# A change to a kernel

A Trainium2 kernel in raw Bass. Each change is traced through the code before it is run; then its result is given, and at the end why.

## The inputs

From the reference program:

~~~python
kernel_name = 'mk_cond_seq_d2_seqx_r4_11c476'
~~~

The reference program's inputs, by name, type and shape:

~~~text
x: float32 [64, 64, 256]
cond_1024: float32 [64, 256]
mask_BxSxSx11_ik0: int32 [64, 64, 64, 11]
L0_cond_W_self: float32 [256, 512]
L0_cond_b_self: float32 [256]
L0_cond_w_bias: float32 [11]
L0_cond_b_bias: float32 []
L0_cond_Wq: float32 [2, 256, 256]
L0_cond_bq: float32 [2, 256]
L0_cond_Wk: float32 [2, 256, 256]
L0_cond_bk: float32 [2, 256]
L0_cond_Wout: float32 [2, 16, 16, 256]
L0_cond_bout: float32 [2, 256]
L1_cond_Wqkv: float32 [256, 768]
L1_cond_bqkv: float32 [768]
L1_cond_Wproj: float32 [256, 256]
L1_cond_bproj: float32 [256]
L1_cond_W1: float32 [256, 1024]
L1_cond_b1: float32 [1024]
L1_cond_W2: float32 [1024, 256]
L1_cond_b2: float32 [256]
L1_cond_Wt: float32 [256, 1536]
L1_cond_bt: float32 [1536]
L1_cond_g1: float32 [256]
L1_cond_be1: float32 [256]
L1_cond_g2: float32 [256]
L1_cond_be2: float32 [256]
~~~

## The kernel

This version passes the check below. Parts that the changes do not touch are left out, as marked.

~~~python
from contextlib import ExitStack
import numpy as np
import concourse.bass as bass
import concourse.mybir as mybir
F32 = mybir.dt.float32
F32R = mybir.dt.float32r
I32 = mybir.dt.int32
ALU = mybir.AluOpType
ACT = mybir.ActivationFunctionType
AX = mybir.AxisListType
NB = 64
N = 64
# ... lines 13 to 17 left out
NG = NB // GB
# ... lines 19 to 32 left out
def build(nc, xT, x, adj, condT, wSx_in, wSq_in, wL0, wT, wA, wM1, wM2, vecs, rows, ident_in, out):
# ... lines 34 to 39 left out
    with ctx:
        def sem(name):
            return ctx.enter_context(nc.semaphore(name))
        def sems(name, n):
            return [sem(f"{name}{i}") for i in range(n)]
# ... lines 45 to 119 left out
        wm2 = wms[:, 2048:4096].rearrange("p (j n) -> p j n", j=8)
        Xw = X[:, :, :].rearrange("p t f -> p (t f)")
        wt = Xw[:, 5120:8192].rearrange("p (j n) -> p j n", j=2)
        wSq = Xw[:, 4608:5120].rearrange("p (j n) -> p j n", j=2)
        cT = Xw[:, 4352:4480].rearrange("p (j b) -> p j b", j=2)
        cE = Xw[:, 4480:4608].rearrange("p (j b) -> p j b", j=2)
        rowB = Xw[0:64, 3328:4352]
        gS = Xw[0:64, 2304:3328]
        qS = Xw[0:64, 2048:2304]
        TP = Xw[:, 1536:2048].rearrange("p (c b) -> p c b", c=8)
        boT = Xw[:, 1024:1536]
        qbs = Xw[:, 0:1024].rearrange("p (g i f) -> p g i f", g=2, i=2)
        d_c, d_sq, d_sx, d_vec, d_gk, d_gv, d_gq, d_id, d_t, d_rows, d_qbm, d_gm, d_out = (
            sem(n) for n in ("d_c", "d_sq", "d_sx", "d_vec", "d_gk", "d_gv", "d_gq", "d_id", "d_t", "d_rows",
                             "d_qbm", "d_gm", "d_out"))
        d_ad = sem("d_ad")
        d_q, d_m1, d_m2 = (sems(n, 4) for n in ("d_q", "d_m1", "d_m2"))
        d_qb = sem("d_qb")
        d_x, d_xt, d_kd0, d_kd1, d_gt, d_gtm = (
            sems(n, k) for n, k in (("d_x", 3), ("d_xt", 2), ("d_kd0", 2), ("d_kd1", 2),
                                    ("d_gt", 2), ("d_gtm", 2)))
        s_qbm, s_qd, s_mod, s_gatem, s_self, s_tsf, s_K, s_V, s_Q, s_S, s_T, s_O = (
            sem(n) for n in ("s_qbm", "s_qd", "s_mod", "s_gatem", "s_self", "s_tsf", "s_K", "s_V", "s_Q", "s_S", "s_T", "s_O"))
        s_th, s_K1, s_Q1, s_V1, s_S1, s_T1, s_O1, s_R1, s_pj, s_m1, s_m2 = (
            sem(n) for n in ("s_th", "s_K1", "s_Q1", "s_V1", "s_S1", "s_T1", "s_O1", "s_R1", "s_pj", "s_m1", "s_m2"))
        s_warm, s_setup, s_wql, s_bo, s_si, s_silu, s_tp, s_ab, s_gs, s_qs = (
            sem(n) for n in ("s_warm", "s_setup", "s_wql", "s_bo", "s_si", "s_silu", "s_tp", "s_ab", "s_gs", "s_qs"))
        s_nz, s_sf, s_l2, s_l3, s_l4, s_bias, s_sb, s_mx, s_kr, s_rec, s_o, s_x1 = (
            sem(n) for n in ("s_nz", "s_sf", "s_l2", "s_l3", "s_l4", "s_bias", "s_sb", "s_mx", "s_kr", "s_rec", "s_o",
                             "s_x1"))
        s_bs, s_ba, s_be, s_xn, s_k1, s_m1x, s_d1, s_rc1, s_o1, s_y, s_gh, s_gl, s_y2 = (
            sem(n) for n in ("s_bs", "s_ba", "s_be", "s_xn", "s_k1", "s_m1x", "s_d1", "s_rc1", "s_o1", "s_y", "s_gh",
                             "s_gl", "s_y2"))
        s_ce, s_q4, s_wqh, s_adf, s_sfT, s_v0, s_q0, s_p, s_pt, s_wah, s_w1h, s_w2h = (
            sem(n) for n in ("s_ce", "s_q4", "s_wqh", "s_adf", "s_sfT", "s_v0", "s_q0", "s_p", "s_pt", "s_wah", "s_w1h", "s_w2h"))
        s_v1d = sem("s_v1d")
        s_hf, s_q1, s_v1, s_e1, s_pt1, s_ot, s_g = (
            sem(n) for n in ("s_hf", "s_q1", "s_v1", "s_e1", "s_pt1", "s_ot", "s_g"))
        s_half, s_sfh, s_sfl, s_zk, s_zv, s_vo, s_zk1, s_zv1, s_vo1, s_l1, s_sub, s_oa, s_us, s_u, s_wal, s_w1l, s_w2l = (
            sem(n) for n in ("s_half", "s_sfh", "s_sfl", "s_zk", "s_zv", "s_vo", "s_zk1", "s_zv1", "s_vo1", "s_l1", "s_sub", "s_oa", "s_us",
                             "s_u", "s_wal", "s_w1l", "s_w2l"))
        s_pw, s_hh, s_hl, s_xb, s_x2, s_oh, s_ol, s_xb2, s_x3 = (
            sem(n) for n in ("s_pw", "s_hh", "s_hl", "s_xb", "s_x2", "s_oh", "s_ol", "s_xb2", "s_x3"))
        def v(name, c=0, w=1):
            a = VEC[name][0] + c
            return vec[:, a:a + w]
        def spread(ap, n):
            return ap.unsqueeze(len(ap.shape)).to_broadcast([*ap.shape, n])
        xTv = xT.rearrange("(c p) t -> p c t", p=128)
        xv = x.rearrange("(t p) f -> p t f", p=128)
        outv = out.rearrange("(t p) f -> p t f", p=128)
        adjv = adj.rearrange("(i p) c -> p i c", p=128)
        block = ctx.enter_context(nc.Block())
        def values_bank(g):
            return 2 if g == NG - 1 else 3
        def outputs_bank(g, i, r):
            return 2 * r if g == NG - 1 and i else 4 + 2 * i + r
        def turned_outputs_bank(g):
            return 2 if g == NG - 2 else 1
        def projection_bank(g):
            return 3 if g in (NG - 4, NG - 3) else 0
        def bank(g, q):
            return (q if q < 2 else 2 + q) if g == 0 else 4 + (q + 2) % 4
        @block.sync
        def _(e):
            def load_x(g):
                e.dma_start(xs[g % 3][:, :, :], xTv[:, :, g * GT:(g + 1) * GT]).then_inc(d_x[g % 3], 16)
            def load_adj(g):
                e.dma_start(ad[:, :, :], adjv[:, 2 * g:2 * g + 2, :]).then_inc(d_ad, 16)
            def load_query(g):
                q4 = qb_mem[g * GB:(g + 1) * GB, :].rearrange("(i b) f -> b i f", b=2)
                for b in range(2):
                    e.dma_start(qbt[64 * b:64 * b + 64, :, :], q4[b].unsqueeze(0).to_broadcast([64, 2, 256])
                                ).then_inc(d_qb, 16)
            def load_gate(g):
                q4 = gate_mem[g * GB:(g + 1) * GB, 0:512].rearrange("(i b) f -> b i f", b=2)
                for b in range(2):
                    e.dma_start(gt[g % 2][64 * b:64 * b + 64, :, :], q4[b].unsqueeze(0).to_broadcast([64, 2, 512])
                                ).then_inc(d_gt[g % 2], 16)
            def load_gate_mlp(g):
                q4 = gate_mem[g * GB:(g + 1) * GB, 512:1024].rearrange("(i b) f -> b i f", b=2)
                for b in range(2):
                    e.dma_start(gtm[g % 2][64 * b:64 * b + 64, :, :], q4[b].unsqueeze(0).to_broadcast([64, 2, 512])
                                ).then_inc(d_gtm[g % 2], 16)
# ... lines 204 to 222 left out
                    e.wait_ge(s_adf, s)
                    load_adj(s)
                if 1 <= s <= NG:
                    g = s - 1
                    e.wait_ge(s_kr, g // 2 + 1)
                    if g >= 2:
                        e.wait_ge(s_S, 2 * (g - 1))
                    if g < 2:
                        e.wait_ge(s_zk, 2)
                    for k in range(8):
                        e.dma_start(Kd0[g % 2][16 * k:16 * k + 16, :, :, 20 * (k % 4):20 * (k % 4) + 20].rearrange(
                            "p c b m -> p (c b) m"), Kr[16 * k:16 * k + 16, g % 2, :, :].rearrange(
                                "p c (b m) -> p (c b) m", m=M)).then_inc(d_kd0[g % 2], 16)
                if s == 1:
                    e.wait_ge(s_adf, 1)
                    load_adj(1)
                if 3 <= s < 7:
                    k = s - 3
                    if k == 0:
                        e.wait_ge(s_wql, 1)
                    e.dma_start(wAs[:, :, k * 256:(k + 1) * 256], wA[:, :, k * 256:(k + 1) * 256]).then_inc(d_q[k], 16)
                if s == 3:
                    e.wait_ge(s_gs, 2)
                    e.dma_start(gate_mem, gS).then_inc(d_gm, 16)
                if s == 5:
                    e.wait_ge(d_gm, 16)
            def scatter(g):
                e.wait_ge(s_k1, g + 1)
                if g == 0:
                    e.wait_ge(s_zk1, 2)
                if g >= 2:
                    e.wait_ge(s_S1, 2 * (g - 1))
                for k in range(8):
                    e.dma_start(Kd1[g % 2][16 * k:16 * k + 16, :, :, 64 * (k % 2):64 * (k % 2) + 64].rearrange(
# ... lines 257 to 262 stand in the diff
                    e.wait_ge(s_x1, NT)
                    load_gate(0)
                    load_gate(1)
                if 3 <= s < 7:
                    k = s - 3
                    e.dma_start(wm1[:, :, k * 256:(k + 1) * 256], wM1[:, :, k * 256:(k + 1) * 256]).then_inc(d_m1[k], 16)
# ... lines 269 to 280 stand in the diff
                    load_gate_mlp(s - 1)
                store(s - 2)
            e.dma_start(cT, condT.rearrange("(c p) b -> p c b", p=128)).then_inc(d_c, 16)
            e.dma_start(wSq, wSq_in).then_inc(d_sq, 16)
            load_x(0)
            e.dma_start(wSx[:, :, :], wSx_in).then_inc(d_sx, 16)
            e.dma_start(vec[:, :], vecs).then_inc(d_vec, 16)
            e.dma_start(ident[:, :], ident_in).then_inc(d_id, 16)
            load_x(1)
            e.dma_start(wG[:, :, 0:512], wL0[:, :, 512:1024]).then_inc(d_gk, 16)
            e.dma_start(wG[:, :, 512:1024], wL0[:, :, 1024:1536]).then_inc(d_gv, 16)
# ... lines 292 to 300 stand in the diff
            e.dma_start(boT, rows[1:3, :].rearrange("k f -> (k f)").unsqueeze(0).to_broadcast([128, 512])
                        ).then_inc(d_rows, 16)
            e.wait_ge(d_qbm, 16)
            load_query(2)
            for s in range(NG + 2):
                gat(s)
            scatter(0)
            for s in range(1, NG + 3):
                att(s)
            for g in range(2):
                e.wait_ge(s_x3, 2 * g + 2)
                load_gate_mlp(g + 2)
                store(g)
            store(2)
            for s in range(5, NG + 2):
                mlp(s)
            e.wait_ge(d_out, 16 * NT)
        @block.tensor
        def _(e):
            def turn(out, x):
                return e.transpose(out, x, ident[:, :])
            def product(out, weights, acts, n):
                for j in range(n):
                    for p, q in TERMS:
                        last = e.matmul(out, weights(p, j), acts(q, j), start=j == 0 and p + q == 0,
                                        stop=j == n - 1 and p == 1)
                return last
            def features(g, i):
                if i == 0:
                    e.wait_ge(d_x[g % 3], 16 * (g // 3 + 1))
                    if g == 0:
                        e.wait_ge(d_sx, 16)
                if g == 1:
                    e.wait_ge(s_sf, i + 1)
                elif g:
# ... lines 336 to 390 left out
            def queries(g, d):
# ... lines 392 to 396 left out
                elif g < NG - 1:
# ... lines 398 to 423 left out
                                             Kd0[g % 2][64 * r:64 * r + 64, 2 * d + c, 2 * i + b, :], start=True, stop=True)
                a.then_inc(s_S, 1)
            def weights_turned(g, i):
                e.wait_ge(s_p, 2 * g + i + 1)
                if i:
                    e.wait_ge(s_pt, 4 * g + 2)
                elif g:
                    e.wait_ge(s_o, 2 * g)
                p = t0[i][:, :, :, :].rearrange("p k h m -> p (k h m)")
                for r in range(2):
                    for c in range(4):
                        k = 4 * r + c
                        a = turn(PS[:, 6 + r, c * 128:(c + 1) * 128], p[:, k * 128:(k + 1) * 128])
                    a.then_inc(s_T, 1)
            def outputs(g, i):
                e.wait_ge(s_pt, 2 * (2 * g + i + 1))
                e.wait_ge(s_v0, g + 1)
                if g == 0:
                    e.wait_ge(s_vo, 4)
                if i == 0:
                    e.wait_ge(s_sb, 2 * g + 2)
                elif g == NG - 1:
                    e.wait_ge(s_k1, 2)
                    e.wait_ge(s_v1, 1)
                for r in range(2):
                    for c in range(4):
                        for b in range(2):
                            a = e.matmul(PS[64 * b:64 * b + 64, outputs_bank(g, i, r), c * VE:(c + 1) * VE],
                                         PT0[i][:, r, c * 128 + 64 * b:c * 128 + 64 * b + 64],
                                         Vd0[g % 2][:, 2 * i + b, 4 * r + c, :], start=True, stop=True)
                a.then_inc(s_O, 1)
            def modulation():
                e.wait_ge(d_t, 16)
# ... lines 457 to 462 stand in the diff
                a.then_inc(s_mod, 1)
                for k, m in enumerate((2, 5)):
                    for j in range(2):
                        a = e.matmul(PS[0:64, 5, k * 256:(k + 1) * 256], cE[:, j, :], wt[:, j, m * 256:(m + 1) * 256],
                                     start=j == 0, stop=j == 1)
                a.then_inc(s_gatem, 1)
            def gat(s):
                a = s - 2
                if s < NG:
                    features(s, 0)
                    features(s, 1)
                if s == 1:
                    all_query_parts()
                if s == NG:
                    values(s - 1)
                if 0 <= a < NG:
                    scores(a, 0)
                if 1 <= a <= NG:
                    outputs(a - 1, 1)
                if s % 2:
                    turn_features(s)
                if 1 <= s < NG:
                    values(s - 1)
                if s % 2:
                    keys(s)
                if 0 <= a < NG:
                    scores(a, 1)
                if 1 <= s <= NG:
                    queries(s - 1, 0)
                if s % 2 == 0 and s < NG:
                    turn_features(s)
                if s == NG:
                    queries(s - 1, 1)
# ... lines 496 to 499 left out
                if s == NG:
                    turn_norm(1)
# ... lines 502 to 506 left out
            def turn_norm(n):
                e.wait_ge(s_xn, 2 * n + 2)
                if n:
                    e.wait_ge(s_hf, n)
                    if n == NG + 2:
                        e.wait_ge(s_y, NG - 2)
                else:
                    e.wait_ge(s_v0, NG - 1)
                for i in range(2):
                    for c in range(2):
                        a = turn(PS[:, 3, c * GT + i * 128:c * GT + (i + 1) * 128], xn[n % 2][:, i, c * 128:(c + 1) * 128])
                a.then_inc(s_th, 1)
# ... lines 519 to 536 left out
            def keys1(g):
                e.wait_ge(s_hl, g + 1)
                if g == 0:
                    e.wait_ge(s_wal, 4)
                    e.wait_ge(s_q0, 2 * NG - 1)
                elif g >= 5:
                    e.wait_ge(s_y, g - 4)
                else:
                    e.wait_ge(s_k1, g)
                    if g == 2:
                        e.wait_ge(s_o, NT)
                for c in range(2):
                    a = product(PS[:, 0, c * GT:(c + 1) * GT],
                                lambda p, j: wAr[:, p, j, 256 + c * 128:256 + (c + 1) * 128],
                                lambda p, j: h[g % 2][:, p, j, :], 2)
                a.then_inc(s_K1, 1)
            def queries1(g):
                e.wait_ge(s_hl, g + 1)
                if g >= 3:
                    e.wait_ge(s_ot, g - 2)
                elif g:
                    e.wait_ge(s_q1, g)
                else:
                    e.wait_ge(s_q0, 2 * NG)
                for c in range(2):
                    a = product(PS[:, 1, c * GT:(c + 1) * GT], lambda p, j: wAr[:, p, j, c * 128:(c + 1) * 128],
                                lambda p, j: h[g % 2][:, p, j, :], 2)
                a.then_inc(s_Q1, 1)
            def values1(g):
                if g == 0:
                    e.wait_ge(s_v0, NG)
                elif g >= 2:
                    e.wait_ge(s_o1, 2 * (g - 1))
                else:
                    e.wait_ge(s_v1, 1)
                    e.wait_ge(s_o, NT)
                for i in range(2):
                    a = product(PS[:, 2, i * 256:(i + 1) * 256], lambda p, j: h[g % 2][:, p, j, i * 128:(i + 1) * 128],
                                lambda q, j: wAr[:, q, j, 768:1024], 2)
                a.then_inc(s_V1, 1)
            def weights_turned1(g, i):
                t = 2 * g + i
                e.wait_ge(s_e1, t + 1)
                if i == 0:
                    e.wait_ge(s_d1, t + 2)
                p = E1[i][:, :, :].rearrange("p h k -> p (h k)")
                for k in range(8):
                    a = turn(PS[:, 4 + 2 * i + k // 4, k % 4 * 128:(k % 4 + 1) * 128], p[:, k * 128:(k + 1) * 128])
                a.then_inc(s_T1, 1)
            def outputs1(g, i):
                t = 2 * g + i
# ... lines 588 to 595 stand in the diff
                    e.wait_ge(s_ot, NG - 1)
                for p in range(8):
                    for q in range(4):
                        a = e.matmul(PS[32 * q:32 * q + 32, 2, 34 * p:34 * p + 34], PT1[i][:, p, 32 * q:32 * q + 32],
                                     Vd1[g % 2][:, 2 * i + q // 2, p, :], start=True, stop=True)
                a.then_inc(s_O1, 1)
            def turn_outputs(g):
                e.wait_ge(s_o1, 2 * g + 2)
                if g < NG - 2:
                    e.wait_ge(s_q1, g + 3)
                elif g == NG - 1:
                    e.wait_ge(s_g, 4)
                for i in range(2):
                    for c in range(2):
                        a = turn(PS[:, turned_outputs_bank(g), c * GT + i * 128:c * GT + (i + 1) * 128], o1[i][:, c * 128:(c + 1) * 128])
                a.then_inc(s_R1, 1)
            def projection(g):
                e.wait_ge(s_ol, g + 1)
                if g < NG - 4:
                    e.wait_ge(s_k1, g + 5)
                elif g == NG - 4:
                    e.wait_ge(s_hf, NG + 2)
                elif g == NG - 3:
                    e.wait_ge(s_y, g)
                elif g == NG - 2:
                    e.wait_ge(s_g, 2)
                else:
                    e.wait_ge(s_y2, 1)
                for i in range(2):
                    for j in range(2):
                        for p, q in TERMS:
                            a = e.matmul(PS[:, projection_bank(g), i * 256:(i + 1) * 256], oT[:, q, j, i * 128:(i + 1) * 128],
                                         wAr[:, p, j, 512:768], start=j == 0 and p + q == 0, stop=j == 1 and p == 1)
                a.then_inc(s_pj, 1)
            def att(s):
# ... lines 631 to 648 stand in the diff
                    values1(s - 1)
                if a >= 2:
                    projection(a - 2)
                turn_outputs(a - 1)
            def hidden(g, q):
                if q == 0:
                    e.wait_ge(s_hl, NG + g + 1)
                    if g == 0:
                        e.wait_ge(s_w1l, 4)
                k = bank(g, q)
                if g:
                    if g == 1 and q < 2:
                        e.wait_ge(s_pt1, NT)
                    else:
                        e.wait_ge(s_g, 8 * (g - 1) + 2 * q + 2)
                elif q == 0:
                    e.wait_ge(s_y, NG - 4)
                elif q == 1:
                    e.wait_ge(s_ot, NG - 2)
                else:
                    e.wait_ge(s_pt1, NT - 1)
                for c in range(2):
                    m = 2 * q + c
                    a = product(PS[:, k, c * GT:(c + 1) * GT], lambda p, j: w1r[:, p, j, m * 128:(m + 1) * 128],
                                lambda p, j: h[g % 2][:, p, j, :], 2)
                a.then_inc(s_m1, 1)
            def second(g, i):
                if g == 0:
                    e.wait_ge(s_w2l, 4)
                e.wait_ge(s_gl, 4 * (g + 1))
                if g < 2 and i == 0:
                    e.wait_ge(s_y, NG - 1 + g)
                elif g < 1:
# ... lines 682 to 688 left out
                a.then_inc(s_m2, 1)
            def mlp(s):
                if s < NG:
                    turn_norm(NG + s)
                for k in range(2):
                    if 1 <= s <= NG:
                        hidden(s - 1, 2 * k)
                        hidden(s - 1, 2 * k + 1)
                    if s >= 2:
                        second(s - 2, k)
            zeros = t0[0][:, 0, 0:4, :].rearrange("p h m -> p (h m)")
            e.wait_ge(s_warm, 1)
            for k in range(6):
                e.matmul(PS[:, 7, 0:128], zeros, zeros, start=True, stop=True)
            e.wait_ge(d_c, 16)
            e.wait_ge(d_sq, 16)
            query_parts(0)
            features(0, 0)
            features(0, 1)
            query_parts(1)
            turn_features(0)
            for s in range(1, NG):
                gat(s)
            turn_norm(0)
            gat(NG)
            keys1(0)
            queries1(0)
            scores(NG - 1, 0)
            turn_norm(2)
            values1(0)
            outputs(NG - 2, 1)
            scores(NG - 1, 1)
            weights_turned(NG - 1, 0)
# ... lines 722 to 737 stand in the diff
            outputs1(NG - 2, 0)
            hidden(0, 1)
            scores1(NG - 1, 1)
            outputs1(NG - 2, 1)
            projection(NG - 3)
            weights_turned1(NG - 1, 0)
            weights_turned1(NG - 1, 1)
            turn_outputs(NG - 2)
            hidden(0, 2)
            hidden(0, 3)
            outputs1(NG - 1, 0)
            hidden(1, 0)
            outputs1(NG - 1, 1)
            hidden(1, 1)
            turn_norm(NG + 2)
            hidden(1, 2)
            projection(NG - 2)
            hidden(1, 3)
            turn_outputs(NG - 1)
            second(0, 0)
            turn_norm(NG + 3)
            second(0, 1)
            hidden(2, 0)
            hidden(2, 1)
            projection(NG - 1)
            hidden(2, 2)
            second(1, 0)
            hidden(2, 3)
            second(1, 1)
            turn_norm(NG + 4)
            hidden(3, 0)
            hidden(3, 1)
            second(2, 0)
# ... lines 771 to 776 left out
        def _(e):
            def features(g, i):
# ... lines 779 to 783 left out
                elif i == 0:
# ... lines 785 to 943 left out
            def statistics(n):
                g = n % NG
                for i in range(2):
                    if n < NG:
                        e.wait_ge(s_x1, 2 * g + i + 1)
                    else:
                        e.wait_ge(s_x2, g + 1)
# ... lines 951 to 974 left out
            def keys1(g):
                e.wait_ge(s_K1, g + 1)
                if g >= 2:
                    e.wait_ge(d_kd1[g % 2], 128 * (g // 2))
                e.tensor_tensor(k1[g % 2][:, :, :], PS[:, 0, :].rearrange("p (c t) -> p c t", c=2),
                                spread(v("bqkv", 2, 2), GT), ALU.add).then_inc(s_k1, 1)
            def odd_values1(g):
                e.wait_ge(s_V1, g + 1)
                for o in range(2):
                    a = e.tensor_copy(
                        Vd1[g % 2][64 * o:64 * o + 64, 1:4:2, :, 17 * o:17 * o + 16],
                        PS[64:128, 2, :].rearrange("p (i x) -> p i x", i=2)[:, :, 128 * o:128 * o + 128]
                        .rearrange("p i (k e) -> p i k e", e=16))
                a.then_inc(s_v1d, 1)
# ... lines 989 to 996 left out
            def gate(g):
                e.wait_ge(s_pj, g + 1)
                e.wait_ge(d_gt[g % 2], 32 * (g // 2 + 1))
                if g:
                    e.wait_ge(s_x2, g)
                e.tensor_tensor(y1[:, :, :], PS[:, projection_bank(g), :].rearrange("p (i f) -> p i f", i=2), gt[g % 2][:, :, 0:256],
                                ALU.mult).then_inc(s_y, 1)
            def att(s):
# ... lines 1005 to 1015 left out
                if s < NG:
                    keys1(s)
                statistics(s + 2)
                odd_values1(s - 1)
# ... lines 1020 to 1022 left out
            def split_hidden(g, q):
# ... lines 1024 to 1029 left out
                elif g:
# ... lines 1031 to 1055 left out
                    gate2(s - 2, 0)
                if 1 <= s <= NG:
                    split_hidden(s - 1, 2)
                if s < NG - 1:
                    normalize(NG + s + 1)
                if 1 <= s <= NG:
                    split_hidden(s - 1, 3)
                if s >= 2:
                    gate2(s - 2, 1)
            e.memset(t0[0][:, 0, 0:4, :], 0.0).then_inc(s_warm, 1)
            e.memset(t0[0][:, 0, 4:8, :], 0.0)
            e.memset(t0[0][:, 1:4, :, :], 0.0).then_inc(s_setup, 1)
            e.memset(t0[1][:, :, :, :], 0.0).then_inc(s_setup, 1)
            e.wait_ge(s_zv, 2)
            for r in range(4):
                for i in range(2):
                    a = e.memset(Vd0[i][HP * r:HP * r + M, :, :, 17 * r + 16:17 * r + 17], 1.0)
                a.then_inc(s_vo, 1)
            gat(0)
            for s in range(1, NG + 1):
                gat(s)
            normalize(3)
            soften(NG - 1, 0)
            rectify(NG - 3, 1)
            keys1(0)
            weigh(NG - 2, 1)
            soften(NG - 1, 1)
            keys1(1)
            weigh(NG - 1, 0)
            rectify(NG - 2, 0)
            maximum(0, 0)
            difference(0, 0)
            weigh_last()
# ... lines 1089 to 1094 stand in the diff
            statistics(4)
            normalize(4)
            for s in range(3, NG + 1):
                att(s)
            maximum(NG - 1, 0)
            difference(NG - 1, 0)
            weigh1(NG - 2, 0)
            maximum(NG - 1, 1)
            difference(NG - 1, 1)
            weigh1(NG - 2, 1)
            gate(NG - 3)
            weigh1(NG - 1, 0)
            split_hidden(0, 0)
            split_hidden(0, 1)
            split_hidden(0, 2)
            weigh1(NG - 1, 1)
            split_hidden(0, 3)
            gate(NG - 2)
            statistics(NG + 3)
            split_hidden(1, 0)
            normalize(NG + 3)
            split_hidden(1, 1)
            gate2(0, 0)
            split_hidden(1, 2)
            split_hidden(1, 3)
            statistics(NG + 4)
            split_hidden(2, 0)
            gate2(0, 1)
            gate(NG - 1)
            split_hidden(2, 1)
            normalize(NG + 4)
            split_hidden(2, 2)
            gate2(1, 0)
# ... lines 1128 to 1140 left out
        def _(e):
# ... lines 1142 to 1209 left out
                    queries(s - 1, 1)
                if 0 <= a < NG:
                    weights_turned(a, 1)
                if s == NG - 1:
                    labels(s)
                if s % 2 == 0 and 4 <= s < 12:
                    k = s // 2 - 2
                    e.wait_ge(d_q[k], 16)
                    e.activation(wAr[:, 0, :, k * 256:(k + 1) * 256], wAs[:, :, k * 256:(k + 1) * 256], ACT.Copy
                                 ).then_inc(s_wah, 1)
            def modulate(n):
                A, B = (mA1, mB1) if n < NG else (mA2, mB2)
                g = n % NG
                e.wait_ge(s_th, n + 1)
                if n == 0:
                    e.wait_ge(s_ab, 8)
                for c in range(2):
                    for b in range(GB):
                        k = g * GB + b
                        a = e.activation(hf[n % 2][:, c, b * N:(b + 1) * N], PS[:, 3, c * GT + b * N:c * GT + (b + 1) * N],
                                         ACT.Identity, bias=B[:, c, k:k + 1], scale=A[:, c, k:k + 1])
                a.then_inc(s_hf, 1)
            def exps1(g, i):
                e.wait_ge(s_d1, 2 * g + i + 1)
                e.activation(E1[i][:, :, :], E1[i][:, :, :], ACT.Exp).then_inc(s_e1, 1)
            def queries1(g):
                e.wait_ge(s_Q1, g + 1)
                for c in range(2):
                    a = e.activation(q1[g % 2][:, c, :], PS[:, 1, c * GT:(c + 1) * GT], ACT.Identity,
                                     bias=bqs[:, 4 + c:5 + c], scale=0.25)
                a.then_inc(s_q1, 1)
            def values1(g):
                e.wait_ge(s_V1, g + 1)
# ... lines 1243 to 1249 stand in the diff
                            .rearrange("p i (k e) -> p i k e", e=16), ACT.Copy)
                a.then_inc(s_v1, 1)
            def weights_turned1(g, i):
                e.wait_ge(s_T1, 2 * g + i + 1)
                e.activation(PT1[i][:, :, :], PS[:, 4 + 2 * i:6 + 2 * i, :].rearrange("p r (k t) -> p (r k) t", t=128), ACT.Copy
                             ).then_inc(s_pt1, 1)
            def outputs1(g):
                e.wait_ge(s_R1, g + 1)
                if g:
                    e.wait_ge(s_ol, g)
                for c in range(2):
                    a = e.activation(oTf[:, c, :], PS[:, turned_outputs_bank(g), c * GT:(c + 1) * GT], ACT.Identity, bias=v("bqkv", 4 + c))
                a.then_inc(s_ot, 1)
            def att(s):
# ... lines 1264 to 1271 stand in the diff
                values1(s - 1)
                outputs1(a - 1)
                if 4 <= s < 8:
                    k = s - 4
                    e.wait_ge(d_m1[k], 16)
                    e.activation(w1r[:, 0, :, k * 256:(k + 1) * 256], wm1[:, :, k * 256:(k + 1) * 256], ACT.Copy
                                 ).then_inc(s_w1h, 1)
                if 9 <= s < 13:
                    k = s - 9
                    e.wait_ge(d_m2[k], 16)
                    e.activation(w2r[:, 0, 2 * k:2 * k + 2, :], wm2[:, 2 * k:2 * k + 2, :], ACT.Copy).then_inc(s_w2h, 1)
            def gelus(g, q):
                n = 4 * g + q
                e.wait_ge(s_m1, n + 1)
                if n >= 2:
                    e.wait_ge(s_gl, n - 1)
                for c in range(2):
                    e.activation(g32[q % 2][:, c, :], PS[:, bank(g, q), c * GT:(c + 1) * GT], ACT.Gelu,
                                 bias=v("b1", 2 * q + c)).then_inc(s_g, 1)
            def mlp(s):
                if s < NG:
                    modulate(NG + s)
                if 1 <= s <= NG:
                    for q in range(4):
                        gelus(s - 1, q)
            e.wait_ge(d_c, 16)
            e.activation(cE, cT, ACT.Exp, scale=-1.0).then_inc(s_ce, 1)
            for g in range(2):
                for i in range(2):
                    e.wait_ge(s_qd, 2 * g + i + 1)
                    e.activation(qbs[:, g, i, :], PS[:, 4 + 2 * g + i, 0:256], ACT.Copy).then_inc(s_q4, 1)
            gat(0)
            e.wait_ge(d_gq, 16)
            e.activation(wqr[:, 0, :, :], wqs, ACT.Copy).then_inc(s_wqh, 1)
            for s in range(1, NG):
                gat(s)
            modulate(0)
            gat(NG)
            modulate(1)
            queries1(0)
            modulate(2)
            exps(NG - 1, 0)
            values1(0)
# ... lines 1315 to 1328 stand in the diff
            exps1(NG - 1, 1)
            weights_turned1(NG - 1, 0)
            weights_turned1(NG - 1, 1)
            outputs1(NG - 2)
            for q in range(4):
                gelus(0, q)
            gelus(1, 0)
            modulate(NG + 2)
            gelus(1, 1)
            gelus(1, 2)
            outputs1(NG - 1)
            gelus(1, 3)
            modulate(NG + 3)
            for q in range(4):
                gelus(2, q)
            modulate(NG + 4)
            for q in range(4):
                gelus(3, q)
            for s in range(5, NG + 2):
                mlp(s)
        @block.gpsimd
        def _(e):
            def feature_halves(g):
                e.wait_ge(s_sfT, g + 1)
                if g:
                    e.wait_ge(s_Q, 2 * g)
                e.tensor_copy(sfr[:, 0, :, :], sfT[:, :, g % 2, :]).then_inc(s_sfh, 1)
                e.wait_ge(s_sfh, g + 1)
                e.tensor_tensor(sfr[:, 1, :, :], sfT[:, :, g % 2, :], sfr[:, 0, :, :], ALU.subtract).then_inc(s_sfl, 1)
            def label_products(g):
                for i in range(2):
                    t = 2 * g + i
                    e.wait_ge(s_adf, g + 1)
# ... lines 1362 to 1385 left out
            def gat(s):
# ... lines 1387 to 1402 left out
                if s == NG:
                    halves(0)
                if s == 7 or s == 9:
                    root((s - 7) // 2)
                if s == 13 or s == 15:
                    root((s - 9) // 2)
                if 1 <= a <= NG:
                    gather(a - 1, 1)
                if s < NG:
                    feature_halves(s)
                if 0 <= a < NG:
                    gather(a, 0)
            def root(n):
                e.wait_ge(s_be, n + 1)
                e.tensor_tensor(rs[n % 2][:, :], mv[n % 2][:, :, 1], half[:, :], ALU.pow).then_inc(s_pw, 1)
            def halves(n):
                e.wait_ge(s_hf, n + 1)
                if 2 <= n <= NG + 1:
                    e.wait_ge(s_V1, n - 1)
                e.tensor_copy(h[n % 2][:, 0, :, :], hf[n % 2][:, :, :]).then_inc(s_hh, 1)
                e.wait_ge(s_hh, n + 1)
                e.tensor_tensor(h[n % 2][:, 1, :, :], hf[n % 2][:, :, :], h[n % 2][:, 0, :, :], ALU.subtract).then_inc(s_hl, 1)
            def output_halves(g):
                e.wait_ge(s_ot, g + 1)
                if g:
                    e.wait_ge(s_pj, g)
                e.tensor_copy(oT[:, 0, :, :], oTf[:, :, :]).then_inc(s_oh, 1)
                e.wait_ge(s_oh, g + 1)
                e.tensor_tensor(oT[:, 1, :, :], oTf[:, :, :], oT[:, 0, :, :], ALU.subtract).then_inc(s_ol, 1)
            def bias(g):
                e.wait_ge(d_gt[g % 2], 32 * (g // 2 + 1))
                e.wait_ge(s_xn, 2 * g + 2)
                e.tensor_tensor(X[:, 2 * g:2 * g + 2, :], X[:, 2 * g:2 * g + 2, :], gt[g % 2][:, :, 256:512], ALU.add
                                ).then_inc(s_xb, 1)
            def residual(g):
                e.wait_ge(s_xb, g + 1)
                e.wait_ge(s_y, g + 1)
                e.tensor_tensor(X[:, 2 * g:2 * g + 2, :], X[:, 2 * g:2 * g + 2, :], y1[:, :, :], ALU.add
                                ).then_inc(s_x2, 1)
            def att(s):
# ... lines 1443 to 1450 stand in the diff
                    output_halves(a - 1)
                if 4 <= s < 8:
                    k = s - 4
                    e.wait_ge(s_w1h, k + 1)
                    e.tensor_tensor(w1r[:, 1, :, k * 256:(k + 1) * 256], wm1[:, :, k * 256:(k + 1) * 256],
                                    w1r[:, 0, :, k * 256:(k + 1) * 256], ALU.subtract).then_inc(s_w1l, 1)
                if 9 <= s < 13:
                    k = s - 9
                    e.wait_ge(s_w2h, k + 1)
                    e.tensor_tensor(w2r[:, 1, 2 * k:2 * k + 2, :], wm2[:, 2 * k:2 * k + 2, :], w2r[:, 0, 2 * k:2 * k + 2, :],
                                    ALU.subtract).then_inc(s_w2l, 1)
            def bias2(g):
                for i in range(2):
                    t = 2 * g + i
                    e.wait_ge(d_gtm[g % 2], 32 * (g // 2 + 1))
                    e.wait_ge(s_xn, NT + 2 * g + 2)
                    e.tensor_tensor(X[:, t, :], X[:, t, :], gtm[g % 2][:, i, 256:512], ALU.add).then_inc(s_xb2, 1)
            def residual2(g):
                for i in range(2):
                    t = 2 * g + i
                    if t < NT - 1:
                        e.wait_ge(s_xb2, t + 1)
                        e.wait_ge(s_y2, t + 1)
                        e.tensor_tensor(X[:, t, :], X[:, t, :], y2[i][:, :], ALU.add).then_inc(s_x3, 1)
            def mlp(s):
                if s < NG:
                    halves(NG + s)
                bias2(s - 2)
                if s < NG - 1:
                    root(NG + s + 1)
                residual2(s - 2)
            e.memset(half[:, :], -0.5).then_inc(s_half, 1)
            for i in range(2):
# ... lines 1484 to 1492 left out
            halves(1)
            difference(NG - 1, 1)
            halves(2)
# ... lines 1496 to 1498 left out
            halves(3)
            root(4)
# ... lines 1501 to 1506 left out
            root(NG + 3)
            halves(NG + 2)
            residual(NG - 2)
            output_halves(NG - 1)
            root(NG + 4)
            bias2(0)
            halves(NG + 3)
# ... lines 1514 to 1516 left out
            root(NG + 5)
            bias2(1)
            residual2(1)
            halves(NG + 4)
# ... lines 1521 to 1524 left out
def kernel(**inputs):
# ... lines 1526 to 1557 left out
    arrays = {
        "xT": x.T, "x": x, "adj": adj2, "condT": a["cond_1024"].T,
        "wSx": chunks(wSx), "wSq": chunks(wS[256:512]), "wL0": chunks(wL0), "wT": chunks(a["L1_cond_Wt"]),
# ... lines 1561 to 1570 left out
~~~

## The check

Each version is built for the chip and then run in the instruction-level simulator with its race detector on. The run must end, and the outputs must be finite and agree with the reference within bounds. A version can fail by a data race, a semaphore race, a deadlock, NaN or inf, wrong values, a read of memory that it has not written, or a refusal by the build. The simulator fills memory that was never written with NaN and refuses most reads of bytes that still belong to an earlier tile. The race detector takes semaphore waits and drains, with what follows from them, as order. Queue order serves between TensorE's matmuls and transposes, except in the row-tile case below; on another engine it does not order a compute instruction's write after an earlier compute instruction's read, whatever the distance. It also counts as data races, when nothing orders them, two engines on one PSUM bank and 32-partition quadrant, reads included; two matmuls from different row tiles of one tiling mode into one bank and quadrant; and two Pool instructions in which different Q7 cores both read or both write the same 16 partitions, the cores being counted from each operand's start partition. A wait on an engine's compute instruction covers its earlier compute instructions. Most reads of SBUF or PSUM bytes last written under another tensor's name are refused, padding included.

## Change 1, to the kernel above

~~~diff
--- before.py
+++ after.py
@@ -257,6 +257,9 @@
                         "p c b k -> p (c b) k"), k1[g % 2][16 * k:16 * k + 16, :, :].rearrange(
                             "p c (b k) -> p (c b) k", k=N)).then_inc(d_kd1[g % 2], 16)
             def att(s):
+                if 5 <= s <= NG + 2:
+                    e.wait_ge(s_x2, s - 4)
+                    load_gate(s - 3)
                 if s < NG:
                     scatter(s)
                 if s == 2:
@@ -269,12 +272,8 @@
                 if 8 <= s < 12:
                     k = s - 8
                     e.dma_start(wm2[:, 2 * k:2 * k + 2, :], wM2[:, 2 * k:2 * k + 2, :]).then_inc(d_m2[k], 16)
-                if 5 <= s <= NG + 2:
-                    e.wait_ge(s_x2, s - 4)
-                    load_gate(s - 3)
-                if s == 12:
-                    load_gate_mlp(0)
-                    load_gate_mlp(1)
+                if s == 12 or s == 14:
+                    load_gate_mlp(s // 2 - 6)
             def mlp(s):
                 if s <= NG:
                     e.wait_ge(s_x3, 2 * (s - 2))
@@ -292,9 +291,10 @@
             e.dma_start(wqs, wL0[:, :, 0:512]).then_inc(d_gq, 16)
             load_adj(0)
             load_x(2)
-            e.dma_start(wt, wT).then_inc(d_t, 16)
+            e.dma_start(wt[:, :, 0:768], wT[:, :, 0:768]).then_inc(d_t, 16)
             e.wait_ge(s_qs, 1)
             e.dma_start(qb_mem, qS).then_inc(d_qbm, 16)
+            e.dma_start(wt[:, :, 768:1536], wT[:, :, 768:1536]).then_inc(d_t, 16)
             e.dma_start(rowB, rows[3:7, :].rearrange("k f -> (k f)").unsqueeze(0).to_broadcast([64, 1024])
                         ).then_inc(d_rows, 16)
             e.dma_start(boB[:, :], rows[0, :].unsqueeze(0).to_broadcast([128, 256])).then_inc(d_rows, 16)
@@ -457,6 +457,8 @@
                 e.wait_ge(s_silu, 1)
                 e.wait_ge(s_q4, 4)
                 for k, m in enumerate((0, 1, 2, 3, 6, 7, 8, 9)):
+                    if m == 6:
+                        e.wait_ge(d_t, 32)
                     for j in range(2):
                         a = e.matmul(PS[:, 4, k * 64:(k + 1) * 64], wt[:, j, m * 128:(m + 1) * 128], cE[:, j, :],
                                      start=j == 0, stop=j == 1)
@@ -588,8 +590,7 @@
                 e.wait_ge(s_pt1, t + 1)
                 if i == 0 and g < NG - 1:
                     e.wait_ge(s_v1, g + 2)
-                    if g >= 1:
-                        e.wait_ge(s_v1d, g)
+                    e.wait_ge(s_v1d, g + 1)
                 else:
                     e.wait_ge(s_o1, t)
                 if t == NT - 2:
@@ -631,18 +632,16 @@
                 a = s - 2
                 scores1(a, 0)
                 outputs1(a - 1, 0)
-                if 3 < s < NG:
+                if s < NG:
                     keys1(s)
-                elif s == NG:
+                else:
                     hidden(0, 0)
                 turn_norm(s + 1)
                 scores1(a, 1)
                 outputs1(a - 1, 1)
+                queries1(s - 1)
                 if s > 3:
-                    queries1(s - 1)
                     values1(s - 1)
-                else:
-                    keys1(s)
                 weights_turned1(a, 0)
                 weights_turned1(a, 1)
                 if s == 3:
@@ -722,16 +721,15 @@
             keys1(1)
             outputs(NG - 1, 0)
             weights_turned(NG - 1, 1)
-            queries1(1)
+            turn_norm(3)
             scores1(0, 0)
             outputs(NG - 1, 1)
-            turn_norm(3)
+            queries1(1)
             scores1(0, 1)
             values1(1)
             keys1(2)
             weights_turned1(0, 0)
             weights_turned1(0, 1)
-            queries1(2)
             for s in range(3, NG + 1):
                 att(s)
             scores1(NG - 1, 0)
@@ -1089,6 +1087,7 @@
             rectify(NG - 2, 1)
             maximum(0, 1)
             difference(0, 1)
+            odd_values1(1)
             keys1(2)
             rectify(NG - 1, 0)
             rectify(NG - 1, 1)
@@ -1243,7 +1242,7 @@
                 if g == 0:
                     e.wait_ge(s_vo1, 2)
                 for o in range(2):
-                    for b in range(2 if g < 2 else 1):
+                    for b in range(1 if g else 2):
                         a = e.activation(
                             Vd1[g % 2][64 * o:64 * o + 64, b:4:2, :, 17 * o:17 * o + 16],
                             PS[64 * b:64 * b + 64, 2, :].rearrange("p (i x) -> p i x", i=2)[:, :, 128 * o:128 * o + 128]
@@ -1264,8 +1263,7 @@
                 a = s - 2
                 exps1(a, 0)
                 modulate(s + 1)
-                if s > 3:
-                    queries1(s - 1)
+                queries1(s - 1)
                 exps1(a, 1)
                 weights_turned1(a, 0)
                 weights_turned1(a, 1)
@@ -1315,14 +1313,13 @@
             weights_turned(NG - 1, 0)
             exps(NG - 1, 1)
             weights_turned(NG - 1, 1)
+            modulate(3)
+            exps1(0, 0)
             queries1(1)
-            exps1(0, 0)
-            modulate(3)
             exps1(0, 1)
             weights_turned1(0, 0)
             weights_turned1(0, 1)
             values1(1)
-            queries1(2)
             for s in range(3, NG + 1):
                 att(s)
             exps1(NG - 1, 0)
@@ -1443,8 +1440,12 @@
                 a = s - 2
                 if 2 <= a <= NG + 1:
                     bias(a - 2)
-                halves(s + 1)
-                root(s + 2)
+                if s == 3:
+                    root(s + 2)
+                    halves(s + 1)
+                else:
+                    halves(s + 1)
+                    root(s + 2)
                 if 2 <= a <= NG + 1:
                     residual(a - 2)
                 if 1 <= a <= NG:
~~~

### Trace

1. The hunks in order:
   - Sync att: `load_gate(s - 3)`, behind `s_x2`, moves ahead of `scatter(s)`. `load_gate_mlp(1)` moves from s = 12 to s = 14 (`gtm`, `d_gtm`).
   - Sync preamble: the `wt` load becomes two column halves, 0:768 and 768:1536, both on `d_t`. The second is issued after the `s_qs` wait and the `qb_mem` store.
   - PE modulation: adds `d_t` ≥ 32 at m == 6.
   - PE outputs1: waits `s_v1d` ≥ g + 1 for every g < NG-1 at i == 0.
   - PE att: `keys1(s)` comes early for all s < NG; `queries1(s - 1)` runs for every s.
   - PE startup: `turn_norm(3)` and `queries1(1)` exchange places; `queries1(2)` leaves.
   - DVE: adds `odd_values1(1)`.
   - ACT: values1 takes only even blocks from g = 1; queries1 and modulate(3) move.
   - Pool att: at s == 3, root goes before halves.

2. Sync att: can `s_x2` ≥ s-4 ahead of `scatter(s)` lock up? At s = 5 it asks for `residual(0)`, which Pool runs in att(4), since a-2 = s-4. That needs `s_y` ≥ 1, hence `projection(0)` in PE att(4). `scatter(4)` was issued in sync att(4). Nothing in that printed chain asks for `scatter(5)`. At the last trip, s = NG+2, the load is group NG-1 and no scatter follows. The buffer `gt[g % 2]` is free because `s_x2` = s-4 covers gate(s-5), its DVE reader, and bias(s-5), by `s_xb`. Closed.

3. `load_gate_mlp(s // 2 - 6)` gives 0 at s = 12 and 1 at s = 14. Each raises `d_gtm` of its own slot by 32, as bias2 expects. Closed.

4. DVE/ACT split of values: group 1 now goes through `odd_values1(1)`, and att(3) continues with group 2. So group g raises `s_v1d` to g, where formerly it reached g-1. For outputs1(0,0), `s_v1d` ≥ 1 means group 1 has left bank 2; for g = 5, ≥ 6 means group 6; for g = NG-2, ≥ NG-1 means the last group. Each count is reachable, and values1(g+1) is issued before the wait.

5. Are the zeros and ones in `Vd1[1]` in place before `odd_values1(1)` writes there? It waits `s_V1` ≥ 2. PE `values1(1)` waited `s_v1` ≥ 1, which ACT raised in values1(0) after `s_vo1` ≥ 2. Thus the ones are ordered before. The ones' own order after the zeros sits in left-out lines, but that order is untouched. ACT reads partitions 0:64 of bank 2 while DVE reads 64:128; these are different quadrants, which by the Trainium skill's PSUM page do not collide. The source starts at partition 64 and the destination at 64*o, an operand form that the same function already uses. Bank 2 is refilled by values1(2) after `s_o1` ≥ 2, hence after outputs1(0), which waited for both readers. Closed.

6. Startup order. PE: turn_norm(3), scores1(0,0), outputs(NG-1,1), queries1(1), scores1(0,1), values1(1), keys1(2). turn_norm(3) needs `s_xn` ≥ 8 from DVE normalize(3), issued early, and `s_hf` ≥ 3 from modulate(2), which is before it on ACT. ACT modulate(3), exps1(0,0), queries1(1) follow in the same sense. DVE `odd_values1(1)` stands after difference(0,1), whose scores precede values1(1) on PE. keys1(2) waits `s_k1` ≥ 2, already raised by then. No cycle.

7. att(3): PE scores1(1,0), outputs1(0,0), keys1(3), turn_norm(4), scores1(1,1), outputs1(0,1), queries1(2). ACT exps1(1,0), modulate(4), queries1(2), exps1(1,1) agrees. turn_outputs(0) asks `s_q1` ≥ 3, which queries1(2) gives. Pool's root(5) waits `s_be` ≥ 6, from DVE statistics(5), after DVE keys1(3). That asks `s_K1` ≥ 4, and PE keys1(3) asks `s_hl` ≥ 4, meaning halves(3), already issued. halves(4) is not on that path as printed. The left-out DVE lines in att do not alter the printed edges.

8. The `wt` halves: which columns are read? m = 0..3 take 0:512, and m = 6..9 take 768:1280 behind `d_t` ≥ 32. The gate products m = 2 and 5 take 512:768 and 1280:1536, after that wait on the same queue. Column coverage is right if 16 means the first half.

9. Does 16 mean the first half? `modulation()` still begins with `e.wait_ge(d_t, 16)`. The increments are `wt[:, :, 0:768]` → `d_t` 16 and `wt[:, :, 768:1536]` → `d_t` 16. Between their issues, sync executes `e.wait_ge(s_qs, 1)` and the start of the `qb_mem` store. Sync does not wait on `d_t`, so only something reached through `s_qs` could order the first completion before the second's start.

10. Could `s_qs` imply the first half? Its producer lines are left out. It cannot come after the whole of modulation: m == 6 needs `d_t` ≥ 32, which needs the second load, which needs `s_qs`. The name and `qb_mem` place it with the query rows rather than with `wt`; no printed line has it wait on `d_t`.

11. Both loads can therefore be outstanding on sync's queue. The Trainium skill's DMA page says that completion is not FIFO per issuing engine, and that two DMAs in flight sharing one semaphore let a wait for the first count be filled by the second's engine increments. The value 16 can be made up of the second half's increments, and m = 0 would then read columns 0:128 without order. The 32 wait is sound, because it is the total. The 16 wait is not.

12. Do other shared counts contrast? `d_kd1` waits take 128 multiples for eight loads, `d_out` waits for the total, and weight quarters have `d_q[k]` each. `d_ad` reloads follow `s_adf`. The partial wait on `d_t` has no such guard.

13. Weighing: the moves in steps 2 to 7 close. The split on `d_t` leaves a wait of 16 that either of two unordered loads can help meet. A semaphore race is the forecast, with the data race on `wt` as its companion. The remaining doubt is the left-out producer of `s_qs`.

Verdict before the run: it fails with a semaphore race (chance of passing: 10 in 100).

### Result

The version failed with a semaphore race.

~~~text
SemaphoreRace: PE (I-812) waits for semaphore $108 d_t >= 16, which can be met by SP (I-64) (incremented it to 16) and also by SP (I-67) (incremented it to 32): on hardware the wait may pass after either.
~~~

## Trying a fix

Step 11 found this fault: the message's `d_t` >= 16 is `modulation()`'s first wait, met by SP I-64 (`wt` 0:768) or, in part, by SP I-67 (`wt` 768:1536). The second half needs a semaphore of its own, which keeps the early start on the first half.

~~~diff
--- before.py
+++ after.py
@@ -134,4 +134,5 @@
                              "d_qbm", "d_gm", "d_out"))
         d_ad = sem("d_ad")
+        d_t2 = sem("d_t2")
         d_q, d_m1, d_m2 = (sems(n, 4) for n in ("d_q", "d_m1", "d_m2"))
         d_qb = sem("d_qb")
@@ -295,5 +296,5 @@
             e.wait_ge(s_qs, 1)
             e.dma_start(qb_mem, qS).then_inc(d_qbm, 16)
-            e.dma_start(wt[:, :, 768:1536], wT[:, :, 768:1536]).then_inc(d_t, 16)
+            e.dma_start(wt[:, :, 768:1536], wT[:, :, 768:1536]).then_inc(d_t2, 16)
             e.dma_start(rowB, rows[3:7, :].rearrange("k f -> (k f)").unsqueeze(0).to_broadcast([64, 1024])
                         ).then_inc(d_rows, 16)
@@ -459,5 +460,5 @@
                 for k, m in enumerate((0, 1, 2, 3, 6, 7, 8, 9)):
                     if m == 6:
-                        e.wait_ge(d_t, 32)
+                        e.wait_ge(d_t2, 16)
                     for j in range(2):
                         a = e.matmul(PS[:, 4, k * 64:(k + 1) * 64], wt[:, j, m * 128:(m + 1) * 128], cE[:, j, :],
~~~

Each semaphore now has one DMA and one wait for its total, so neither half can help meet the other's wait. Products m = 6 to 9, and then 2 and 5, stand after both waits. The patch costs one more semaphore. The greater risk is a second fault among the moved attention steps or in a left-out line; the printed bank, `hf` and `h` reuse waits appear to hold. Chance of passing: 83 in 100.

The patched version passed the check.

The run confirms that the message goes once each half has its own semaphore, and that no second fault shows in the simulator; the patched version was not run on a chip. The patch cures the fault and keeps the split and both issue places, at the price of one semaphore. A wait by sync for `d_t` ≥ 16 before the second load would also do, but would hold up what sync issues next.

## Why change 1 failed

For a wait for at least a count, an increment that it did not count is safe when it is ordered after the wait, or after the increments that the wait counted. The second half's was ordered after neither. The rule is the race detector's, and the DMA page gives its ground. Before the change one load of all 1536 columns fed `d_t`, so its full count meant everything. On a chip the matmuls for m = 0 to 3 could read columns 0:512 before they land; wrong data on a chip was not run.

The trace in hindsight. The forecast was right. Steps 9 and 11 decide it, and both hold. Step 10 argued from names because the producer of `s_qs` is left out; the message settles that doubt, since it finds both increments able to meet the wait. Steps 5 and 7 also touch left-out lines (the zeroing of `Vd1`, parts of DVE's att). The moves closed in steps 2 to 7 stand unchanged in the patched version, whose pass agrees with those closings. The `wt` data race that step 13 adds as companion is not in the message; the patch removes its cause as well.

To carry over. When one DMA is split into several on the same semaphore, look for any wait on less than the new total: unless the later pieces' increments are ordered after that wait, or after the increments that it counts, that count does not say which piece landed. A wait between the issues serves only if it gives such an order; sync's wait for `s_qs` stood between these two and did not.
